# A change to a kernel

A Trainium2 kernel in Tile. Each change is traced through the code before it is run; then its result is given, and at the end why.

## The kernel

This version passes the check below. Lines that stand in the diff are not repeated here, as marked.

~~~python
from contextlib import ExitStack
import numpy as np
import concourse.bacc as bacc
import concourse.bass as bass
import concourse.tile as tile
from concourse import mybir
from concourse._compat import with_exitstack
from concourse.bass_utils import run_bass_kernel_spmd
# ... lines 9 to 14 stand in the diff
AF = mybir.ActivationFunctionType
ALU = mybir.AluOpType
AX = mybir.AxisListType
P = 128
C = 256
CK = C // P
BLK = 512
TT = BLK // P
D0 = 64
NH = 16
DK = 16
HG = 4
NG = NH // HG
# ... lines 28 to 33 stand in the diff
    tc: tile.TileContext,
    x_in: bass.AP,
    wqk0T: bass.AP,
    bqk0: bass.AP,
    wv0T: bass.AP,
    bv0: bass.AP,
    wo0T: bass.AP,
    bo0: bass.AP,
    wfT: bass.AP,
    bf: bass.AP,
    wqkv1T: bass.AP,
    wo1T: bass.AP,
    wrT: bass.AP,
    wkT: bass.AP,
    wvT: bass.AP,
    mu: bass.AP,
    cosd: bass.AP,
    sind: bass.AP,
    out: bass.AP,
):
    nc = tc.nc
    B, T, _ = x_in.shape
# ... lines 56 to 62 stand in the diff
    pav = ctx.enter_context(tc.tile_pool(name="pav", bufs=2, space=PSUM))
    ident = const.tile([P, P], F32, name="ident")
    make_identity(nc, ident)
    ident_b = const.tile([P, P], BF16, name="ident_b")
    make_identity(nc, ident_b)
    ident_h = const.tile([P, P], F16, name="ident_h")
    make_identity(nc, ident_h)
    mask_b = const.tile([P, P], BF16, name="mask_b")
    make_causal_mask(nc, mask_b, mask_val=NEG)
    maskT_b = const.tile([P, P], BF16, name="maskT_b")
    nc.gpsimd.memset(maskT_b, 0.0)
    nc.gpsimd.affine_select(
# ... lines 75 to 80 stand in the diff
        return t
    def load_row(ap, name, cols):
        t = const.tile([P, cols], F32, name=name)
        nc.sync.dma_start(t, ap.partition_broadcast(P))
        return t
    def load_x(b, qb):
        t = work.tile([P, TT, C], F32, tag="x", name=f"x_{b}_{qb}", bufs=3)
        nc.sync.dma_start(
            t, x_in[b, qb * BLK : (qb + 1) * BLK, :].rearrange("(t p) c -> p t c", p=P)
        )
# ... lines 91 to 99 stand in the diff
    bf_bc = load_row(bf, "bf_bc", C)
    wo0 = const.tile([D0 + 1, C + 1], F32, name="wo0")
    nc.gpsimd.memset(wo0, 0.0)
    nc.gpsimd.memset(wo0[D0 : D0 + 1, C : C + 1], 1.0)
    nc.sync.dma_start(wo0[:D0, :C], wo0T)
    wqkv1 = load_w(wqkv1T, "wqkv1", 3 * C)
    wo1 = load_w(wo1T, "wo1", C)
    wr = load_w(wrT, "wr", C)
    wk = load_w(wkT, "wk", C)
    wv = load_w(wvT, "wv", C)
    mu_sb = const.tile([P, 2, CK], F32, name="mu_sb")
    nc.sync.dma_start(mu_sb, mu)
    omu_sb = const.tile([P, 2, CK], F32, name="omu_sb")
    nc.vector.tensor_scalar(omu_sb, mu_sb, -1.0, 1.0, ALU.mult, ALU.add)
    cos_sb = const.tile([P, T // P, DK // 2], F32, name="cos_sb")
    nc.sync.dma_start(cos_sb, cosd)
    sin_sb = const.tile([P, T // P, DK // 2], F32, name="sin_sb")
    nc.sync.dma_start(sin_sb, sind)
    nsin_sb = const.tile([P, T // P, DK // 2], F32, name="nsin_sb")
# ... lines 119 to 125 stand in the diff
    )
    nc.vector.tensor_scalar(wcf, wcf, 448.0, -448.0, ALU.min, ALU.max)
    nc.vector.tensor_scalar(
        wce.bitcast(I32), wcf.bitcast(I32), 0x7F800000, None, ALU.bitwise_and
    )
    nc.vector.tensor_scalar(wcm, wce, 2.0**-6, 1.5 * 2.0**20, ALU.max, ALU.mult)
    nc.vector.tensor_tensor(wcf, wcf, wcm, ALU.add)
# ... lines 133 to 169 stand in the diff
            for t in range(TT):
                nc.tensor.transpose(
                    pt[:, k, t * P : (t + 1) * P], src[:, t, k * P : (k + 1) * P], ident
# ... lines 173 to 269 stand in the diff
                    nc.scalar.activation(pT[:, j, c0:], sc[:, j, c0:], AF.Exp, scale=D0**-0.5)
            return pT, c0s
        def weighted(kts, pT, c0s):
            for j, (kt, c0) in enumerate(zip(kts, c0s)):
                nc.tensor.matmul(
                    av[: D0 + 1, c0:], v0[kt // TT][:, kt % TT, :], pT[:, j, c0:],
# ... lines 276 to 289 stand in the diff
                o = po[:, t - t0, :]
                nc.tensor.matmul(
                    o[:, : C + 1], cx[:, t * P : (t + 1) * P], wo0, start=True, stop=True
                )
                rs = small.tile([P, 1], F32, tag="rs0", name=f"rs_{tag}_{t}")
                nc.vector.reciprocal(rs, o[:, C : C + 1])
# ... lines 296 to 477 stand in the diff
        nc.vector.tensor_tensor(
# ... lines 479 to 502 stand in the diff
                nc.vector.scalar_tensor_tensor(
# ... lines 504 to 509 stand in the diff
            for k in range(CK):
                nc.tensor.matmul(
                    pk[:, d, :], wk[:, k, d * P : (d + 1) * P], xk[:, k, :],
                    start=(k == 0), stop=(k == CK - 1),
                )
# ... lines 515 to 525 stand in the diff
        nc.vector.tensor_tensor(sg, po.rearrange("p a n -> p (a n)"), sg, ALU.mult)
        xf = x.rearrange("p t c -> p (t c)")
        nc.gpsimd.tensor_tensor(xf, xf, sg, ALU.add)
# ... lines 529 to 546 stand in the diff
    )
    ang = np.outer(np.arange(T, dtype=np.float32), theta.astype(np.float32))
    lay = lambda a: np.ascontiguousarray(
        a.astype(np.float32).reshape(T // P, P, DK // 2).transpose(1, 0, 2)
    )
    return lay(np.cos(ang)), lay(np.sin(ang))
def kernel(**inputs):
    a = {n: np.asarray(v) for n, v in inputs.items()}
    x = a["L0_attn_y_all"]
    B, T, _ = x.shape
    cos, sin = _rope_tables(T)
    def T_(*names):
        return np.concatenate([a[n].T for n in names], axis=1)
# ... lines 560 to 567 stand in the diff
        "bo0": a["L0_attn_bo"],
        "wfT": T_("L0_ffn_weight"),
        "bf": a["L0_ffn_bias"],
        "wqkv1T": T_("L1_attn_W_Q", "L1_attn_W_K", "L1_attn_W_V"),
        "wo1T": T_("L1_attn_W_O"),
        "wrT": T_("L1_ffn_W_r"),
        "wkT": T_("L1_ffn_W_k"),
        "wvT": T_("L1_ffn_W_v"),
        "mu": np.stack([cols(a["L1_ffn_mu_r"]), cols(a["L1_ffn_mu_k"])], axis=1),
        "cosd": cos,
        "sind": sin,
    }
    nc = bacc.Bacc("TRN2", target_bir_lowering=False, num_devices=1)
    arrays, args = {}, []
    for name, v in given.items():
        v = np.ascontiguousarray(v)
        arrays[f"in_{name}"] = v
        args.append(
            nc.dram_tensor(
                f"in_{name}", v.shape, mybir.dt.from_np(v.dtype), kind="ExternalInput"
            ).ap()
        )
    args.append(nc.dram_tensor("out_y", (B, T, C), F32, kind="ExternalOutput").ap())
    with tile.TileContext(nc) as tc:
        seq_kernel(tc, *args)
    r = run_bass_kernel_spmd(nc, [arrays], core_ids=[0])
    return r.results[0]["out_y"]
~~~

## The check

Each version is built for the chip and then run in the instruction-level simulator with its race detector on. The run must end, and the outputs must be finite and agree with the reference within bounds. A version can fail by a data race, a semaphore race, a deadlock, NaN or inf, wrong values, a read of memory that it has not written, or a refusal by the build. The simulator fills memory that was never written with NaN and refuses most reads of bytes that still belong to an earlier tile. Tile gives a tile its slot at its first write; tiles of one tag take their slots in the order in which the code first writes them, while other ready work may be reordered; a deadlock over slots is found when the kernel is built. The race detector takes semaphore waits and drains, with what follows from them, as order. Queue order serves between TensorE's matmuls and transposes, except in the row-tile case below; on another engine it does not order a compute instruction's write after an earlier compute instruction's read, whatever the distance. It also counts as data races, when nothing orders them, two engines on one PSUM bank and 32-partition quadrant, reads included; two matmuls from different row tiles of one tiling mode into one bank and quadrant; and two Pool instructions in which different Q7 cores both read or both write the same 16 partitions, the cores being counted from each operand's start partition. A wait on an engine's compute instruction covers its earlier compute instructions. Most reads of SBUF or PSUM bytes last written under another tensor's name are refused, padding included.

## Change 1, to the kernel above

~~~diff
--- before.py
+++ after.py
@@ -9,6 +9,7 @@
 from concourse.masks import make_causal_mask, make_identity
 F32 = mybir.dt.float32
 F16 = mybir.dt.float16
+F32R = mybir.dt.float32r
 BF16 = mybir.dt.bfloat16
 FP8 = mybir.dt.float8e4
 I32 = mybir.dt.int32
@@ -28,6 +29,29 @@
 SLOT = 32
 LN_EPS = 1e-5
 NEG = -1e30
+W2, W4, PT = 8, 5, 4
+def weave(main, *sides):
+    gen, n = main
+    done = [0] * len(sides)
+    live = [True] * len(sides)
+    step = 0
+    for _ in gen:
+        step += 1
+        for i, (g, m, over) in enumerate(sides):
+            want = -(-m * step // max(over, 1))
+            while live[i] and done[i] < want:
+                try:
+                    next(g)
+                except StopIteration:
+                    live[i] = False
+                done[i] += 1
+    for i, (g, _, _) in enumerate(sides):
+        if live[i]:
+            for _ in g:
+                pass
+def chain(*gens):
+    for g in gens:
+        yield from g
 @with_exitstack
 def seq_kernel(
     ctx: ExitStack,
@@ -56,7 +80,7 @@
     NB = T // BLK
     PSUM = bass.MemoryType.PSUM
     const = ctx.enter_context(tc.tile_pool(name="const", bufs=1))
-    kv = ctx.enter_context(tc.tile_pool(name="kv", bufs=NB))
+    kv = ctx.enter_context(tc.tile_pool(name="kv", bufs=NB + 1))
     work = ctx.enter_context(tc.tile_pool(name="work", bufs=2))
     small = ctx.enter_context(tc.tile_pool(name="small", bufs=4))
     ps = ctx.enter_context(tc.tile_pool(name="ps", bufs=3, space=PSUM))
@@ -75,6 +99,8 @@
         out=maskT_b, in_=maskT_b, pattern=[[1, P]], compare_op=ALU.is_ge,
         fill=NEG, base=0, channel_multiplier=-1,
     )
+    mhalf = const.tile([P, TT], F32, name="mhalf")
+    nc.gpsimd.memset(mhalf, -0.5)
     def load_w(ap, name, cols):
         t = const.tile([P, CK, cols], F32, name=name)
         nc.sync.dma_start(t, ap.rearrange("(k p) n -> p k n", p=P))
@@ -91,9 +117,9 @@
         return t
     order = [(b, qb) for b in range(B) for qb in range(NB)]
     xs = {order[0]: load_x(*order[0])}
-    wqk0 = load_w(wqk0T, "wqk0", 2 * D0)
+    wqk0 = load_w(wqk0T, "wqk0", 4 * D0)
     wv0 = load_w(wv0T, "wv0", D0)
-    bqk = const.tile([P, 1], F32, name="bqk")
+    bqk = const.tile([P, 2], F32, name="bqk")
     nc.sync.dma_start(bqk, bqk0)
     bv_bc = load_row(bv0, "bv_bc", D0)
     bo_bc = load_row(bo0, "bo_bc", C)
@@ -119,7 +145,7 @@
     nc.vector.tensor_scalar_mul(nsin_sb, sin_sb, -1.0)
     wf16 = const.tile([P, CK, C], F16, name="wf16")
     wcf, wce, wcm = (
-        work.tile([P, CK * C], F32, tag="w2", name=f"wc{i}", bufs=6) for i in range(3)
+        work.tile([P, CK * C], F32, tag="w2", name=f"wc{i}", bufs=W2) for i in range(3)
     )
     nc.sync.dma_start(
         wcf.rearrange("p (k n) -> p k n", k=CK), wfT.rearrange("(k p) n -> p k n", p=P)
@@ -133,37 +159,42 @@
     nc.vector.tensor_tensor(
         wf16.rearrange("p k n -> p (k n)"), wcf, wcm, ALU.subtract
     )
-    NPAD = 2
     pads = []
-    for i in range(NPAD):
-        t = const.tile([P, 2 * NH, SLOT], F32, name=f"pad{i}")
-        nc.gpsimd.memset(t, 0.0)
-        nc.gpsimd.memset(t[:, NH:, DK : DK + 1], 1.0)
+    for i in range(3):
+        t = const.tile([P, TT, HG, SLOT], F32R, name=f"pad{i}")
+        nc.gpsimd.memset(t.bitcast(F32), 0.0)
         pads.append(t)
+    ones = const.tile([P, P], F32R, name="ones")
+    nc.gpsimd.memset(ones.bitcast(F32), 0.0)
+    for h in range(HG):
+        nc.gpsimd.memset(ones[h * SLOT : h * SLOT + 2, :].bitcast(F32), 1.0)
     def sc_tile(name, dtype=F32):
         return ps.tile([P, 2, BLK], dtype, tag="sc", name=name)
+    def bank(name):
+        return pav.tile([P, BLK], F32, tag="av", name=name)
+    def half(name, dtype=F32):
+        return work.tile([P, BLK], dtype, tag="w2", name=name, bufs=W2)
     def layernorm(x, dst, tag):
         mv = small.tile([P, TT, 2], F32, tag="mv", name=f"mv_{tag}")
         for t in range(TT):
             st = small.tile([P, 6], F32, tag="st", name=f"st_{tag}_{t}")
             nc.vector.bn_stats(st, x[:, t, :])
             nc.vector.bn_aggr(mv[:, t, :], st)
+            if t == 1:
+                yield
         v = small.tile([P, TT], F32, tag="v", name=f"v_{tag}")
-        nc.vector.tensor_scalar_add(v, mv[:, :, 1], LN_EPS)
-        s = small.tile([P, TT], F32, tag="s", name=f"s_{tag}")
-        nc.scalar.activation(s, v, AF.Sqrt)
+        nc.gpsimd.tensor_scalar(v, mv[:, :, 1], LN_EPS, None, ALU.add)
         y = small.tile([P, TT], F32, tag="y", name=f"y_{tag}")
-        nc.vector.reciprocal(y, s)
-        a = small.tile([P, TT], F32, tag="a", name=f"a_{tag}")
-        nc.vector.tensor_tensor(a, v, y, ALU.mult)
-        nc.vector.tensor_tensor(a, a, y, ALU.mult)
-        nc.vector.tensor_scalar(a, a, -0.5, 1.5, ALU.mult, ALU.add)
-        nc.vector.tensor_tensor(y, y, a, ALU.mult)
+        nc.gpsimd.tensor_tensor(y, v, mhalf, ALU.pow)
+        yield
         for t in range(TT):
             nc.vector.tensor_scalar(
                 dst[:, t, :], x[:, t, :], mv[:, t, 0:1], y[:, t : t + 1],
                 ALU.subtract, ALU.mult, saturate=False,
             )
+            if t == 1:
+                yield
+        yield
     def transposed(src, dst, tag):
         pt = sc_tile(f"pt_{tag}")
         for k in range(CK):
@@ -173,97 +204,113 @@
                 )
         nc.vector.tensor_copy(dst[:, 0, :], pt[:, 0, :])
         nc.scalar.copy(dst[:, 1, :], pt[:, 1, :])
+        yield
     def w4(name, dtype=F32):
-        return work.tile([P, CK * BLK], dtype, tag="w4", name=name, bufs=6)
+        return work.tile([P, CK * BLK], dtype, tag="w4", name=name, bufs=W4)
     def w4n(name):
         return w4(name).rearrange("p (t c) -> p t c", t=TT)
     def w4t(name):
         return w4(name).rearrange("p (k n) -> p k n", k=CK)
-    def norm_t(x, tag):
-        xn = w4n(f"xn_{tag}")
-        layernorm(x, xn, tag)
-        xT = w4t(f"xT_{tag}")
-        transposed(xn, xT, tag)
-        return xT
     def token_mm(dst, lhsT, w, t):
         for k in range(CK):
             nc.tensor.matmul(
                 dst, lhsT[:, k, t * P : (t + 1) * P], w[:, k, :],
                 start=(k == 0), stop=(k == CK - 1),
             )
+    def shift_rows(nm, pad, heads, name):
+        hi, lo = pad[:, :, :heads, 0], pad[:, :, :heads, 1]
+        nc.vector.tensor_copy(hi, nm)
+        nc.vector.tensor_tensor(lo, nm, hi.bitcast(F32), ALU.subtract)
+        pt = bank(f"pt_{name}")
+        for t in range(TT):
+            nc.tensor.transpose(
+                pt[:, t * P : (t + 1) * P],
+                pad[:, t, :, :].rearrange("p h s -> p (h s)").bitcast(F32), ident,
+            )
+        sh = work.tile([P, BLK], F32R, tag="sh", name=name, bufs=3)
+        nc.scalar.copy(sh, pt)
+        return sh
     kT0, v0 = {}, {}
     def l0_attention(b, qb, x):
         tag = f"a0_{b}_{qb}"
-        xT = norm_t(x, tag)
+        xn = w4n(f"xn_{tag}")
+        yield from layernorm(x, xn, tag)
+        for t in range(TT):
+            nc.gpsimd.tensor_tensor(x[:, t, :], x[:, t, :], bo_bc, ALU.add)
+        xT = w4t(f"xT_{tag}")
+        yield from transposed(xn, xT, tag)
         pq = sc_tile(f"pq_{tag}")
-        for k in range(CK):
-            nc.tensor.matmul(
-                pq[:, 0, :], wqk0[:, k, :], xT[:, k, :], start=(k == 0), stop=(k == CK - 1)
-            )
-        for t in range(TT):
-            token_mm(pq[:, 1, t * D0 : (t + 1) * D0], xT, wv0, t)
-        qT = work.tile([P, BLK], F32, tag="qT0", name=f"qT_{tag}", bufs=1)
-        kT = kv.tile([P, BLK], F32, tag="kT0", name=f"kT_{tag}")
-        nc.gpsimd.memset(qT[D0:, :], 0.0)
-        nc.gpsimd.memset(kT[D0:, :], 0.0)
-        nc.vector.tensor_scalar_add(qT[:D0, :], pq[:D0, 0, :], bqk[:D0, :])
-        nc.vector.tensor_scalar_add(kT[:D0, :], pq[D0:, 0, :], bqk[D0:, :])
-        nc.gpsimd.memset(kT[D0 : D0 + 1, :], 1.0)
-        va = kv.tile([P, TT, D0 + 1], F32, tag="v0", name=f"v_{tag}")
+        for i in range(2):
+            for k in range(CK):
+                nc.tensor.matmul(
+                    pq[:, i, :], wqk0[:, k, i * P : (i + 1) * P], xT[:, k, :],
+                    start=(k == 0), stop=(k == CK - 1),
+                )
+        qh = half(f"qh_{tag}", F32R)
+        nc.scalar.activation(qh, pq[:, 0, :], AF.Identity, bias=bqk[:, 0:1])
+        ql = half(f"ql_{tag}", F32R)
+        nc.vector.scalar_tensor_tensor(
+            ql, pq[:, 0, :], bqk[:, 0:1], qh.bitcast(F32), ALU.add, ALU.subtract
+        )
+        kT = kv.tile([P, BLK], F32R, tag="kT0", name=f"kT_{tag}", bufs=NB)
+        nc.scalar.activation(kT, pq[:, 1, :], AF.Identity, bias=bqk[:, 1:2])
+        nc.vector.scalar_tensor_tensor(
+            kT[D0:, :], pq[D0:, 1, :], bqk[D0:, 1:2], kT[D0:, :].bitcast(F32),
+            ALU.add, ALU.subtract,
+        )
+        yield
+        pv = bank(f"pv_{tag}")
+        for t in range(TT):
+            token_mm(pv[:, t * D0 : (t + 1) * D0], xT, wv0, t)
+        va = kv.tile([P, TT, D0 + 1], F32, tag="v0", name=f"v_{tag}", bufs=NB)
         nc.vector.tensor_tensor(
             va[:, :, :D0],
-            pq[:, 1, : TT * D0].rearrange("p (t d) -> p t d", t=TT),
+            pv[:, : TT * D0].rearrange("p (t d) -> p t d", t=TT),
             bv_bc[:, None, :].to_broadcast([P, TT, D0]),
             ALU.add,
         )
         nc.gpsimd.memset(va[:, :, D0 : D0 + 1], 1.0)
         kT0[qb], v0[qb] = kT, va
+        yield
         mx = small.tile([P, TT, NB], F32, tag="mx0", name=f"mx_{tag}")
         for t in range(TT):
             for kb0 in range(0, qb + 1, 2):
                 sc = sc_tile(f"m_{tag}_{t}_{kb0}")
                 for kb in range(kb0, min(kb0 + 2, qb + 1)):
                     w = BLK if kb < qb else (t + 1) * P
-                    nc.tensor.matmul(
-                        sc[:, kb - kb0, :w], qT[:, t * P : (t + 1) * P], kT0[kb][:, :w],
-                        start=True, stop=(kb < qb),
-                    )
+                    for q in (qh, ql):
+                        nc.tensor.matmul(
+                            sc[:, kb - kb0, :w], q[:, t * P : (t + 1) * P], kT0[kb][:, :w],
+                            start=(q is qh), stop=(kb < qb and q is ql),
+                        )
                     if kb == qb:
                         nc.tensor.matmul(
                             sc[:, kb - kb0, w - P : w], ident_b, mask_b,
                             start=False, stop=True,
                         )
                     nc.vector.reduce_max(mx[:, t, kb : kb + 1], sc[:, kb - kb0, :w], axis=AX.X)
+                yield
         nm = small.tile([P, TT], F32, tag="nm0", name=f"nm_{tag}")
         nc.vector.tensor_reduce(nm, mx[:, :, : qb + 1], AX.X, ALU.max, negate=True)
-        pm = pav.tile([P, BLK], F32, tag="av", name=f"pm_{tag}")
-        for t in range(TT):
-            nc.tensor.matmul(
-                pm[D0 : D0 + 1, t * P : (t + 1) * P], nm[:, t : t + 1], ident,
-                start=True, stop=True,
-            )
-        nc.vector.tensor_copy(qT[D0 : D0 + 1, :], pm[D0 : D0 + 1, :])
-        av = pav.tile([P, BLK], F32, tag="av", name=f"av_{tag}")
+        sh = shift_rows(nm[:, :, None], pads[2], 1, f"sh_{tag}")
+        yield
+        av = bank(f"av_{tag}")
         nkt = (qb + 1) * TT
-        steps = []
-        for kt in range(0, nkt, 2):
-            steps.append((kt, kt + 1))
         def weights(kts):
             sc = sc_tile(f"s_{tag}_{kts[0]}")
-            pT = work.tile([P, 2, BLK], F32, tag="pT", name=f"p_{tag}_{kts[0]}", bufs=4)
+            pT = work.tile([P, 2, BLK], F32, tag="pT", name=f"p_{tag}_{kts[0]}", bufs=PT)
             c0s = [max(kt - qb * TT, 0) * P for kt in kts]
             for j, (kt, c0) in enumerate(zip(kts, c0s)):
-                nc.tensor.matmul(
-                    sc[:, j, c0:],
-                    kT0[kt // TT][:, (kt % TT) * P : (kt % TT + 1) * P],
-                    qT[:, c0:],
-                    start=True, stop=(kt < qb * TT),
-                )
-                if kt >= qb * TT:
+                keys = kT0[kt // TT][:, (kt % TT) * P : (kt % TT + 1) * P]
+                nc.tensor.matmul(sc[:, j, c0:], keys, qh[:, c0:], start=True, stop=False)
+                nc.tensor.matmul(sc[:, j, c0:], keys, ql[:, c0:], start=False, stop=False)
+                last = kt < qb * TT
+                nc.tensor.matmul(sc[:, j, c0:], ones, sh[:, c0:], start=False, stop=last)
+                if not last:
                     nc.tensor.matmul(
                         sc[:, j, c0 : c0 + P], ident_b, maskT_b, start=False, stop=True
                     )
-            if c0s[-1] == 0:
+            if kts[0] < qb * TT:
                 nc.scalar.activation(pT, sc, AF.Exp, scale=D0**-0.5)
             else:
                 for j, c0 in enumerate(c0s):
@@ -276,14 +323,17 @@
                     start=(kt == 0), stop=(kt == nkt - 1),
                 )
         last = None
-        for kts in steps:
+        for kt in range(0, nkt, 2):
+            kts = (kt, kt + 1)
             now = (kts, *weights(kts))
             if last is not None:
                 weighted(*last)
             last = now
+            yield
         weighted(*last)
-        cx = work.tile([D0 + 1, BLK], F32, tag="w2", name=f"cx_{tag}", bufs=6)
+        cx = half(f"cx_{tag}")[: D0 + 1, :]
         nc.scalar.copy(cx, av[: D0 + 1, :])
+        yield
         for t0 in range(0, TT, 2):
             po = sc_tile(f"po_{tag}_{t0}")
             for t in (t0, t0 + 1):
@@ -296,182 +346,219 @@
                 nc.vector.scalar_tensor_tensor(
                     x[:, t, :], o[:, :C], rs, x[:, t, :], ALU.mult, ALU.add
                 )
-                nc.gpsimd.tensor_tensor(x[:, t, :], x[:, t, :], bo_bc, ALU.add)
+            yield
     def l0_ffn(b, qb, x):
         tag = f"f0_{b}_{qb}"
         q8 = work.tile([P, TT, C], FP8, tag="q8", name=f"q8_{tag}", bufs=1)
-        layernorm(x, q8, tag)
-        qh = work.tile([P, TT, C], F16, tag="qh", name=f"qh_{tag}", bufs=1)
+        yield from layernorm(x, q8, tag)
+        qh = work.tile([P, TT, C], F16, tag="w2", name=f"qh_{tag}", bufs=W2)
         nc.gpsimd.tensor_copy(qh, q8)
+        for t in range(TT):
+            nc.gpsimd.tensor_tensor(x[:, t, :], x[:, t, :], bf_bc, ALU.add)
+        yield
         pt = sc_tile(f"pt_{tag}", F16)
         for k in range(CK):
             for t in range(TT):
                 nc.tensor.transpose(
                     pt[:, k, t * P : (t + 1) * P], qh[:, t, k * P : (k + 1) * P], ident_h
                 )
-        qhT = work.tile([P, CK, BLK], F16, tag="qhT", name=f"qhT_{tag}", bufs=1)
+        qhT = work.tile([P, CK, BLK], F16, tag="w2", name=f"qhT_{tag}", bufs=W2)
         nc.vector.tensor_copy(qhT, pt)
-        for t in range(TT):
-            nc.gpsimd.tensor_tensor(x[:, t, :], x[:, t, :], bf_bc, ALU.add)
+        yield
         po = sc_tile(f"po_{tag}")
         for t in range(TT):
             token_mm(po[:, t // 2, (t % 2) * C : (t % 2 + 1) * C], qhT, wf16, t)
-        oh = work.tile([P, TT * C], F16, tag="oh", name=f"oh_{tag}", bufs=1)
+        oh = work.tile([P, TT * C], F16, tag="w2", name=f"oh_{tag}", bufs=W2)
         nc.scalar.copy(oh, po.rearrange("p a n -> p (a n)"))
         nc.gpsimd.tensor_tensor(
             x.rearrange("p t c -> p (t c)"), x.rearrange("p t c -> p (t c)"), oh, ALU.add
         )
-    kT1, v1 = {}, {}
-    pad_i = [0]
-    def l1_scores(b, qb, x):
+        yield
+    kT1, v1, q1 = {}, {}, {}
+    VW = NH * (DK + 1) + SLOT - DK - 1
+    def l1_project(b, qb, x):
         tag = f"a1_{b}_{qb}"
-        xT = norm_t(x, tag)
-        kT = kv.tile([P, NG, BLK], F32, tag="kT1", name=f"kT_{tag}")
-        va = kv.tile([P, TT, NH, SLOT], F32, tag="v1", name=f"v_{tag}")
-        nc.gpsimd.memset(va[:, :, :, DK:], 1.0)
+        xn = w4n(f"xn_{tag}")
+        yield from layernorm(x, xn, tag)
+        xT = w4t(f"xT_{tag}")
+        yield from transposed(xn, xT, tag)
+        kT = kv.tile([P, NG, BLK], F32R, tag="kT1", name=f"kT_{tag}")
+        va = kv.tile([P, TT, VW], F32, tag="v1", name=f"v_{tag}")
+        nc.gpsimd.memset(va, 1.0)
         kT1[qb], v1[qb] = kT, va
-        qT = work.tile([P, NG, BLK], F32, tag="qT1", name=f"qT_{tag}", bufs=2)
+        qs = [
+            [
+                work.tile([P, 2, BLK], F32R, tag="qT1", name=f"q{n}_{tag}_{g}", bufs=6)
+                for n in "hl"
+            ]
+            for g in range(0, NG, 2)
+        ]
+        q1[b, qb] = qs
+        H2 = DK // 2
         for t in range(TT):
             it = qb * TT + t
             cols = slice(t * P, (t + 1) * P)
             pq = sc_tile(f"pq_{tag}_{t}")
             token_mm(pq[:, 0, :], xT, wqkv1[:, :, : 2 * C], t)
             token_mm(pq[:, 1, :C], xT, wqkv1[:, :, 2 * C :], t)
+            qk = half(f"qk_{tag}_{t}")
+            nc.scalar.copy(qk, pq[:, 0, :])
             nc.scalar.copy(
-                va[:, t, :, :DK], pq[:, 1, :C].rearrange("p (h d) -> p h d", h=NH)
+                va[:, t, : NH * (DK + 1)].rearrange("p (h d) -> p h d", h=NH)[:, :, :DK],
+                pq[:, 1, :C].rearrange("p (h d) -> p h d", h=NH),
             )
-            pad = pads[pad_i[0] % NPAD]
-            pad_i[0] += 1
-            H2 = DK // 2
-            qk = pq[:, 0, :].rearrange("p (h d) -> p h d", d=H2)
-            ra = work.tile([P, 4 * NH, H2], F32, tag="w2", name=f"ra_{tag}_{t}", bufs=6)
-            nc.vector.tensor_tensor(
-                ra, qk, cos_sb[:, it : it + 1, :].to_broadcast([P, 4 * NH, H2]), ALU.mult
+            yield
+            ra = half(f"ra_{tag}_{t}")
+            nc.gpsimd.tensor_tensor(
+                ra.rearrange("p (h d) -> p h d", d=H2), qk.rearrange("p (h d) -> p h d", d=H2),
+                cos_sb[:, it : it + 1, :].to_broadcast([P, 4 * NH, H2]), ALU.mult,
             )
-            qk2 = pq[:, 0, :].rearrange("p (h z d) -> p h z d", z=2, d=H2)
-            rb = work.tile([P, 2 * NH, 2, H2], F32, tag="w2", name=f"rb_{tag}_{t}", bufs=6)
+            qk2 = qk.rearrange("p (h z d) -> p h z d", z=2, d=H2)
+            rb = half(f"rb_{tag}_{t}")
+            rb2 = rb.rearrange("p (h z d) -> p h z d", z=2, d=H2)
             for z, s in ((0, nsin_sb), (1, sin_sb)):
-                nc.vector.tensor_tensor(
-                    rb[:, :, z, :], qk2[:, :, 1 - z, :],
+                nc.gpsimd.tensor_tensor(
+                    rb2[:, :, z, :], qk2[:, :, 1 - z, :],
                     s[:, it : it + 1, :].to_broadcast([P, 2 * NH, H2]), ALU.mult,
                 )
+            qd = half(f"qd_{tag}_{t}")
             nc.gpsimd.tensor_tensor(
-                pad[:, :, :DK],
-                ra.rearrange("p (h z) d -> p h (z d)", z=2),
-                rb.rearrange("p h z d -> p h (z d)"),
+                qd.rearrange("p (h z d) -> p h z d", z=2, d=DK),
+                *(
+                    r[:, :C].rearrange("p (h d) -> p h d", d=DK)[:, :, None, :]
+                    .to_broadcast([P, NH, 2, DK])
+                    for r in (ra, rb)
+                ),
                 ALU.add,
             )
-            nc.gpsimd.memset(pad[:, :NH, DK : DK + 1], 0.0)
-            def slots(first, name):
-                pt = pav.tile([P, BLK], F32, tag="av", name=name)
-                for g in range(NG):
-                    nc.tensor.transpose(
-                        pt[:, g * P : (g + 1) * P],
-                        pad[:, first + g * HG : first + (g + 1) * HG, :].rearrange(
-                            "p h s -> p (h s)"
-                        ),
-                        ident,
-                    )
-                return pt.rearrange("p (g n) -> p g n", g=NG)
-            nc.scalar.copy(kT[:, :, cols], slots(NH, f"kt_{tag}_{t}"))
-            q0 = work.tile([P, NG, P], F32, tag="w2", name=f"q0_{tag}_{t}", bufs=6)
-            nc.scalar.copy(q0, slots(0, f"qt_{tag}_{t}"))
-            mx = small.tile([P, NB, NH], F32, tag="mx1", name=f"mx_{tag}_{t}")
+            nc.gpsimd.tensor_tensor(ra[:, C:], ra[:, C:], rb[:, C:], ALU.add)
+            kn = half(f"kn_{tag}_{t}", F32R)
+            kn2 = kn.rearrange("p (h z d) -> p h z d", z=2, d=DK)
+            rk = ra[:, C:].rearrange("p (h d) -> p h d", d=DK)
+            nc.scalar.copy(kn2[:, :, 0, :], rk)
+            nc.vector.tensor_tensor(
+                kn2[:, :, 1, :], rk, kn2[:, :, 0, :].bitcast(F32), ALU.subtract
+            )
+            yield
+            pk = bank(f"pk_{tag}_{t}")
+            for g in range(NG):
+                nc.tensor.transpose(
+                    pk[:, g * P : (g + 1) * P], kn[:, g * P : (g + 1) * P].bitcast(F32), ident
+                )
+            nc.scalar.copy(kT[:, :, cols], pk.rearrange("p (g n) -> p g n", g=NG))
+            pt = bank(f"pt_{tag}_{t}")
+            for g in range(NG):
+                nc.tensor.transpose(
+                    pt[:, g * P : (g + 1) * P], qd[:, g * P : (g + 1) * P], ident
+                )
+            for g, (qh, ql) in enumerate(qs):
+                src = pt[:, 2 * g * P : 2 * (g + 1) * P].rearrange("p (g n) -> p g n", g=2)
+                nc.scalar.copy(qh[:, :, cols], src)
+                nc.vector.tensor_tensor(
+                    ql[:, :, cols], src, qh[:, :, cols].bitcast(F32), ALU.subtract
+                )
+            yield
+    shifts = {}
+    def l1_maxima(b, qb, g):
+        tag = f"m1_{b}_{qb}_{g}"
+        qh, ql = (q[:, g % 2, :] for q in q1[b, qb][g // 2])
+        mx = small.tile([P, TT, HG, NB], F32, tag="mx1", name=f"mx_{tag}")
+        for t in range(TT):
+            cols = slice(t * P, (t + 1) * P)
             for kb in range(qb + 1):
                 w = BLK if kb < qb else (t + 1) * P
-                for g in range(NG):
-                    scs = [sc_tile(f"m_{tag}_{t}_{kb}_{g}_{i}") for i in range(2)]
+                scs = [sc_tile(f"m_{tag}_{t}_{kb}_{i}") for i in range(2)]
+                for q in (qh, ql):
                     for h in range(HG):
                         r = slice(h * SLOT, (h + 1) * SLOT)
                         nc.tensor.matmul(
-                            scs[h // 2][:, h % 2, :w], q0[r, g, :], kT1[kb][r, g, :w],
-                            start=True, stop=(kb < qb),
+                            scs[h // 2][:, h % 2, :w], q[r, cols], kT1[kb][r, g, :w],
+                            start=(q is qh), stop=(kb < qb and q is ql),
                         )
-                    if kb == qb:
-                        for h in range(HG):
-                            nc.tensor.matmul(
-                                scs[h // 2][:, h % 2, w - P : w], ident_b, mask_b,
-                                start=False, stop=True,
-                            )
-                    for i in range(2):
-                        h0 = g * HG + 2 * i
-                        nc.vector.reduce_max(
-                            mx[:, kb, h0 : h0 + 2], scs[i][:, :, :w], axis=AX.X
+                if kb == qb:
+                    for h in range(HG):
+                        nc.tensor.matmul(
+                            scs[h // 2][:, h % 2, w - P : w], ident_b, mask_b,
+                            start=False, stop=True,
                         )
-            nc.vector.tensor_reduce(
-                pad[:, :NH, DK], mx[:, : qb + 1, :].rearrange("p k h -> p h k"),
-                AX.X, ALU.max, negate=True,
-            )
-            nc.scalar.copy(qT[:, :, cols], slots(0, f"qs_{tag}_{t}"))
-        return qT
-    def l1_context(b, qb, x, qT):
-        tag = f"c1_{b}_{qb}"
+                for i in range(2):
+                    nc.vector.reduce_max(
+                        mx[:, t, 2 * i : 2 * i + 2, kb], scs[i][:, :, :w], axis=AX.X
+                    )
+                yield
+        nm = small.tile([P, TT, HG], F32, tag="nm1", name=f"nm_{tag}")
+        nc.vector.tensor_reduce(nm, mx[:, :, :, : qb + 1], AX.X, ALU.max, negate=True)
+        shifts[b, qb, g] = shift_rows(nm, pads[g % 2], HG, f"sh_{tag}")
+        yield
+    def l1_context(b, qb, g, cn):
+        tag = f"c1_{b}_{qb}_{g}"
+        qh, ql = (q[:, g % 2, :] for q in q1[b, qb][g // 2])
+        sh = shifts.pop((b, qb, g))
         nkt = (qb + 1) * TT
-        cn = w4n(f"cn_{tag}")
-        for g in range(NG):
-            av = pav.tile([P, BLK], F32, tag="av", name=f"av_{tag}_{g}")
-            def weights(kt):
-                c0 = max(kt - qb * TT, 0) * P
-                kcols = slice((kt % TT) * P, (kt % TT + 1) * P)
-                scs = [sc_tile(f"s_{tag}_{g}_{kt}_{i}") for i in range(2)]
+        av = bank(f"av_{tag}")
+        def weights(kt):
+            c0 = max(kt - qb * TT, 0) * P
+            kcols = slice((kt % TT) * P, (kt % TT + 1) * P)
+            scs = [sc_tile(f"s_{tag}_{kt}_{i}") for i in range(2)]
+            for i in range(3):
                 for h in range(HG):
                     r = slice(h * SLOT, (h + 1) * SLOT)
                     nc.tensor.matmul(
-                        scs[h // 2][:, h % 2, c0:], kT1[kt // TT][r, g, kcols],
-                        qT[r, g, c0:], start=True, stop=(kt < qb * TT),
+                        scs[h // 2][:, h % 2, c0:],
+                        ones[r, :] if i == 2 else kT1[kt // TT][r, g, kcols],
+                        sh[r, c0:] if i == 2 else (qh, ql)[i][r, c0:],
+                        start=(i == 0), stop=(i == 2 and kt < qb * TT),
                     )
-                if kt >= qb * TT:
-                    for h in range(HG):
-                        nc.tensor.matmul(
-                            scs[h // 2][:, h % 2, c0 : c0 + P], ident_b, maskT_b,
-                            start=False, stop=True,
-                        )
-                pTs = []
-                for i in range(2):
-                    pT = work.tile(
-                        [P, 2, BLK], F32, tag="pT", name=f"p_{tag}_{g}_{kt}_{i}", bufs=4
-                    )
-                    nc.scalar.activation(
-                        pT[:, :, c0:], scs[i][:, :, c0:], AF.Exp, scale=DK**-0.5
-                    )
-                    pTs.append(pT)
-                return pTs, c0
-            def weighted(kt, pTs, c0):
+            if kt >= qb * TT:
                 for h in range(HG):
                     nc.tensor.matmul(
-                        av[h * SLOT : (h + 1) * SLOT, c0:],
-                        v1[kt // TT][:, kt % TT, g * HG + h, :],
-                        pTs[h // 2][:, h % 2, c0:],
-                        start=(kt == 0), stop=(kt == nkt - 1),
+                        scs[h // 2][:, h % 2, c0 : c0 + P], ident_b, maskT_b,
+                        start=False, stop=True,
                     )
-            last = None
-            for kt in range(nkt):
-                now = (kt, *weights(kt))
-                if last is not None:
-                    weighted(*last)
-                last = now
-            weighted(*last)
-            cs = work.tile([P, BLK], F32, tag="w2", name=f"cs_{tag}_{g}", bufs=6)
-            nc.vector.tensor_copy(cs, av)
-            pt = pav.tile([P, BLK], F32, tag="av", name=f"pt_{tag}_{g}")
-            for t in range(TT):
-                nc.tensor.transpose(
-                    pt[:, t * P : (t + 1) * P], cs[:, t * P : (t + 1) * P], ident
-                )
-            nat = pt.rearrange("p (t h s) -> p t h s", t=TT, h=HG)
-            rs = small.tile([P, TT, HG], F32, tag="rs1", name=f"rs_{tag}_{g}")
-            nc.vector.reciprocal(rs, nat[:, :, :, DK])
-            for t in range(TT):
-                nc.vector.tensor_tensor(
-                    cn[:, t, g * HG * DK : (g + 1) * HG * DK].rearrange(
-                        "p (h d) -> p h d", h=HG
-                    ),
-                    nat[:, t, :, :DK],
-                    rs[:, t, :, None].to_broadcast([P, HG, DK]),
-                    ALU.mult,
-                )
+            pTs = []
+            for i in range(2):
+                pT = work.tile(
+                    [P, 2, BLK], F32, tag="pT", name=f"p_{tag}_{kt}_{i}", bufs=PT
+                )
+                nc.scalar.activation(pT[:, :, c0:], scs[i][:, :, c0:], AF.Exp, scale=DK**-0.5)
+                pTs.append(pT)
+            return pTs, c0
+        def weighted(kt, pTs, c0):
+            for h in range(HG):
+                at = (g * HG + h) * (DK + 1)
+                nc.tensor.matmul(
+                    av[h * SLOT : (h + 1) * SLOT, c0:],
+                    v1[kt // TT][:, kt % TT, at : at + SLOT],
+                    pTs[h // 2][:, h % 2, c0:],
+                    start=(kt == 0), stop=(kt == nkt - 1),
+                )
+        last = None
+        for kt in range(nkt):
+            now = (kt, *weights(kt))
+            if last is not None:
+                weighted(*last)
+            last = now
+            yield
+        weighted(*last)
+        cs = half(f"cs_{tag}")
+        nc.scalar.copy(cs, av)
+        pt = bank(f"pt_{tag}")
+        for t in range(TT):
+            nc.tensor.transpose(pt[:, t * P : (t + 1) * P], cs[:, t * P : (t + 1) * P], ident)
+        nat = pt.rearrange("p (t h s) -> p t h s", t=TT, h=HG)
+        rs = small.tile([P, TT, HG], F32, tag="rs1", name=f"rs_{tag}")
+        nc.vector.reciprocal(rs, nat[:, :, :, DK])
+        nc.vector.tensor_tensor(
+            cn[:, :, g * HG * DK : (g + 1) * HG * DK].rearrange("p t (h d) -> p t h d", h=HG),
+            nat[:, :, :, :DK],
+            rs[:, :, :, None].to_broadcast([P, TT, HG, DK]),
+            ALU.mult,
+        )
+        yield
+    def l1_output(b, qb, x, cn):
+        tag = f"o1_{b}_{qb}"
         cT = w4t(f"cT_{tag}")
-        transposed(cn, cT, tag)
+        yield from transposed(cn, cT, tag)
         po = sc_tile(f"po_{tag}")
         for t in range(TT):
             token_mm(po[:, t // 2, (t % 2) * C : (t % 2 + 1) * C], cT, wo1, t)
@@ -479,24 +566,26 @@
             x.rearrange("p t c -> p (t c)"), po.rearrange("p a n -> p (a n)"),
             x.rearrange("p t c -> p (t c)"), ALU.add,
         )
+        yield
     before = {}
     def l1_ffn(b, qb, x):
         tag = f"f1_{b}_{qb}"
         xn = w4n(f"xn_{tag}")
-        layernorm(x, xn, tag)
-        xs_ = work.tile([P, CK, BLK + 1], F32, tag="xs", name=f"xs_{tag}")
+        yield from layernorm(x, xn, tag)
+        xs_ = work.tile([P, CK, BLK + 1], F32, tag="xs", name=f"xs_{tag}", bufs=1)
         if qb == 0:
             nc.gpsimd.memset(xs_[:, :, 0:1], 0.0)
         else:
-            nc.gpsimd.tensor_copy(xs_[:, :, 0:1], before[0][:, :, BLK : BLK + 1])
-        before[0] = xs_
+            nc.gpsimd.tensor_copy(xs_[:, :, 0:1], before[0])
         cur = xs_[:, :, 1:]
-        transposed(xn, cur, tag)
+        yield from transposed(xn, cur, tag)
+        before[0] = small.tile([P, CK, 1], F32, tag="before", name=f"before_{tag}", bufs=2)
+        nc.gpsimd.tensor_copy(before[0], xs_[:, :, BLK : BLK + 1])
         mixed = []
         for i in range(2):
             m = w4t(f"mix_{tag}_{i}")
             for k in range(CK):
-                tm = work.tile([P, BLK], F32, tag="w2", name=f"tm_{tag}_{i}_{k}", bufs=6)
+                tm = half(f"tm_{tag}_{i}_{k}")
                 nc.scalar.activation(
                     tm, xs_[:, k, :BLK], AF.Copy, scale=omu_sb[:, i, k : k + 1]
                 )
@@ -504,6 +593,7 @@
                     m[:, k, :], cur[:, k, :], mu_sb[:, i, k : k + 1], tm, ALU.mult, ALU.add
                 )
             mixed.append(m)
+            yield
         xr, xk = mixed
         pk = sc_tile(f"pk_{tag}")
         for d in range(CK):
@@ -515,11 +605,13 @@
         ka = w4t(f"ka_{tag}")
         nc.scalar.activation(ka, pk, AF.Relu)
         nc.gpsimd.tensor_tensor(ka, ka, ka, ALU.mult)
+        yield
         pr = sc_tile(f"pr_{tag}")
         for t in range(TT):
             token_mm(pr[:, t // 2, (t % 2) * C : (t % 2 + 1) * C], xr, wr, t)
         sg = w4n(f"sg_{tag}").rearrange("p t c -> p (t c)")
         nc.scalar.activation(sg, pr.rearrange("p a n -> p (a n)"), AF.Sigmoid)
+        yield
         po = sc_tile(f"po_{tag}")
         for t in range(TT):
             token_mm(po[:, t // 2, (t % 2) * C : (t % 2 + 1) * C], ka, wv, t)
@@ -529,18 +621,56 @@
         nc.sync.dma_start(
             out[b, qb * BLK : (qb + 1) * BLK, :].rearrange("(t p) c -> p t c", p=P), x
         )
-    def first(i):
-        x = xs[order[i]]
-        l0_attention(*order[i], x)
-        l0_ffn(*order[i], x)
-        return l1_scores(*order[i], x)
+        yield
+    def before_scores(i):
+        b, qb = order[i]
+        if i > 0:
+            xs[b, qb] = load_x(b, qb)
+        x = xs[b, qb]
+        return chain(l0_attention(b, qb, x), l0_ffn(b, qb, x), l1_project(b, qb, x)), (
+            30 + TT * (qb // 2 + 1) + 2 * (qb + 1)
+        )
+    def n_maxima(i):
+        return TT * (order[i][1] + 1) + 1
+    def n_context(i):
+        return TT * (order[i][1] + 1) + 1
+    N = len(order)
+    for _ in before_scores(0)[0]:
+        pass
+    for _ in l1_maxima(*order[0], 0):
+        pass
+    ending = None
     for i, (b, qb) in enumerate(order):
-        if i + 1 < len(order):
-            xs[order[i + 1]] = load_x(*order[i + 1])
         x = xs[b, qb]
-        qT = first(i)
-        l1_context(b, qb, x, qT)
-        l1_ffn(b, qb, x)
+        cn = w4n(f"cn_{b}_{qb}")
+        total = NG * n_context(i)
+        if i + 1 < N:
+            coming, n_coming = before_scores(i + 1)
+        for g in range(NG):
+            sides = []
+            if g + 1 < NG:
+                sides.append((l1_maxima(b, qb, g + 1), n_maxima(i), n_context(i)))
+                if i + 1 < N:
+                    sides.append((take(coming, n_coming // 3 + 1), n_coming // 3 + 1, n_context(i)))
+                if ending is not None:
+                    sides.append((take(ending, 6), 6, n_context(i)))
+            elif i + 1 < N:
+                for _ in coming:
+                    pass
+                sides.append((l1_maxima(*order[i + 1], 0), n_maxima(i + 1), n_context(i)))
+            weave((l1_context(b, qb, g, cn), n_context(i)), *sides)
+        if ending is not None:
+            for _ in ending:
+                pass
+        ending = chain(l1_output(b, qb, x, cn), l1_ffn(b, qb, x))
+    for _ in ending:
+        pass
+def take(gen, n):
+    for _ in range(n):
+        try:
+            yield next(gen)
+        except StopIteration:
+            return
 def _rope_tables(T):
     theta = np.float32(1.0) / np.float32(10000.0) ** (
         np.arange(0, DK, 2, dtype=np.float32) / np.float32(DK)
@@ -560,8 +690,10 @@
     cols = lambda v: v.reshape(CK, P).T
     given = {
         "x": x,
-        "wqk0T": T_("L0_attn_Wq", "L0_attn_Wk"),
-        "bqk0": np.concatenate([a["L0_attn_bq"], a["L0_attn_bk"]])[:, None],
+        "wqk0T": T_("L0_attn_Wq", "L0_attn_Wq", "L0_attn_Wk", "L0_attn_Wk"),
+        "bqk0": np.stack(
+            [np.concatenate([a[n], a[n]]) for n in ("L0_attn_bq", "L0_attn_bk")], axis=1
+        ),
         "wv0T": T_("L0_attn_Wv"),
         "bv0": a["L0_attn_bv"],
         "wo0T": T_("L0_attn_Wo"),
~~~

### Trace

1. Hunks in order.
- `F32R` is added, with the constants `W2, W4, PT = 8, 5, 4` and the helpers `weave` and `chain`.
- The `kv` pool goes from NB to NB + 1 buffers. `mhalf` is new, and `wqk0` and `bqk` double.
- Three F32R pads of [P, TT, HG, SLOT] and a `ones` matrix replace the old pads. The helpers `bank` (tag "av", 2 slots) and `half` (tag "w2", 8 slots) appear.
- `layernorm` uses Pool `pow`. Many functions become generators with `yield`.
- L0 attention uses high/low F32R parts and `shift_rows` (tag "sh", 3 slots). The F16 tiles of the L0 FFN move to tag "w2".
- `l1_scores` splits into `l1_project` and `l1_maxima`. Rope moves to Pool, `q1` is keyed by (b, qb), and `v1` is packed to VW columns.
- `l1_context` runs per group g. `l1_output` is split off, and `l1_ffn` keeps a small `before` tile.
- The main loop weaves context of block i, maxima of g + 1, the front of block i + 1 and the ending of block i - 1.

2. PSUM size and row tiles. `ps` holds 3 tiles of 2 banks and `pav` holds 2 of one bank, so 8 banks are used. In `l1_maxima`, head h writes `scs[h // 2][:, h % 2, :w]`, one bank per head. The qh and ql matmuls of a head share one row tile, and the mask matmul that follows spans all rows, which is another tiling mode. In `l1_context` the `ones[r, :]` matmul uses the same rows r as the keys. Within one tile, no bank sees two row tiles of one mode.

3. L0 arithmetic. `wqk0` duplicates Wq, so `qh` and `ql` hold q twice. `kT[:D0]` holds the rounded keys and `kT[D0:]` their remainder, rewritten in place with each element read at its own place. One tensor input is in PSUM and the rest in SBUF from partition 64, which is legal. `ones` has rows 0-1, 32-33, 64-65 and 96-97 set, and `pads[2]` fills only h = 0, so only rows 0 and 1 of `sh` contribute: hi plus lo of minus the max. The sum is right.

4. Pool. Do the rope instructions touch PSUM? They read `qk`, a `half` tile copied out by ScalarE, so no. All their operands start at partition 0, so the cores agree. `memset(ones[32:34])` does come from another core than the whole-tile memset, but the write-after-write is on one tile, which Tile tracks. `wo0` has the same shape of dependency, and both memsets there are printed.

5. Is `ones`, written through `.bitcast(F32)` and read as F32R, acceptable to the builder? The value 1.0 is exact. The Trainium skill does not say whether a rounded producer is demanded, so this stays a small open risk.

6. v1 packing. VW = 16 * 17 + 15 = 287. The last head starts at 255 and takes 32 columns, ending at 287. Column DK of each head keeps the memset 1.0, because only `:DK` is copied over it. The extra columns are finite and land in rows that `nat[:, :, :, :DK]` skips. In bounds.

7. Slots of "av". Context holds one bank for its whole run, and L0 `av` can hold the other across yields. When does `shift_rows` in the maxima ask for a third? For g < 3 its count equals `n_context`, so it comes at step n, after the main's `nc.scalar.copy(cs, av)` frees one. At g = 3 the coming chain has been run out. For "pT", context may want 5 tiles with 4 slots when L0 is in between, but the earlier `weighted` depends on nothing that waits, so it may be reordered ahead. No cycle follows.

8. Slots of "qT1". Four per block, six slots: the next block's first pair takes 5 and 6, and its second pair needs pair 0 of this block, last used in context g = 1. Yields of `before_scores` at qb = 0: attention 17, FFN 7, project 17, so 41. `n_coming` is 36, and each third is 13. The first q write comes in yield 32, within the third take (27 to 39), at g = 2. Pair 0 is done by then.

9. Names across batches. `q1[b, qb]` and `shifts[b, qb, g]` carry the batch. Does `kT1`? The line is `kT1[qb], v1[qb] = kT, va`, and readers use `kT1[kb]` and `kT1[kt // TT]`, looked up when the generator reaches them. For i = (b, NB - 1) the next block is (b + 1, 0), so its project rebinds entry 0. The old order projected a block only after the previous block's context, so this could not clash there. Now `coming` runs inside the previous block's groups.

10. Hand run with NB = 4, block (0, 3), next (1, 0), group g = 2. `n_context` and `n_maxima` are both 17. The coming chain takes 13 over 17 steps, `want` = ceil(13 * step / 17).
- Step 4 gives want 4, which is yield 30: `l1_project` of (1, 0) runs `kT1[0], v1[0] = kT, va`. At this point `va` has its memset, and `kT` has had no write.
- The maxima of (0, 3, 3) make one unit per step, t outer and kb inner, so step 5 is t = 1, kb = 0. It reads `kT1[0][r, 3, :512]`, now the tile of batch 1.
- The first write of that tile, `nc.scalar.copy(kT[:, :, cols], ...)`, comes in yield 32, reached at step 7 (13 * 7 / 17 = 5.35, want 6).
So the matmul reads a tile that nothing has written. In the same step `weighted` for kt = 3 reads `v1[0][:, 3, ...]`, which holds only the memset 1.0.

11. Other NB. With NB = 2, `n_context` is 9. The rebind falls in step 3 and the first 128 columns are written in step 4. Step 5 (t = 2, kb = 0) reads 512 columns, of which 384 have no write. With NB = 1, step 2 reaches the t = 0 write and step 3 reads 384 columns of the new tile, 256 of them unwritten. The failure does not depend on NB.

12. Does it need more than one batch? Yes: with B = 1 each qb is bound once. B comes from `x_in.shape` and is not printed. The diff raises the pool to NB + 1 yet pins `kT0` and `v0` at `bufs=NB`. A kT1 slot beyond NB has a use only where a next batch's tile lives beside NB tiles of the current one, so the printed code points to B of at least 2. The L0 tables `kT0` and `v0` are safe: `l0_attention` of a block completes before the next one begins in `chain` order.

13. Remaining places. x has 3 slots and at most blocks i - 1, i and i + 1 are live. `xs_` with one buffer is safe because `before[0]` is copied out after the transposes. `bo` and `bf` are added to x only after the layernorm that reads it.

14. Weighing. The one fault followed to its end is the rebinding of `kT1[0]` and `v1[0]` while the last block of the previous batch still reads them. It first shows as a matmul over keys that have not been written, ahead of the finite wrong values that group 3 would give. It is certain on every schedule if there is more than one batch. The forecast is a read of unwritten memory, with a pass left only for a single batch.

Verdict before the run: it reads memory that it has not written, or goes out of bounds (chance of passing: 17 in 100).

### Result

The version read memory that it had not written, or went out of bounds.

~~~text
RuntimeError: Attempt to read data for sbuf tensor kT_a1_1_0_7888 (id: 772) accessed memory that's uninitialized
~~~

## Trying a fix

Steps 9 and 10 of the trace found this fault. The tile named `kT_a1_1_0` is batch 1, block 0, bound by `kT1[qb], v1[qb] = kT, va` under the previous batch's readers. Keys carrying the batch, as `q1` and `shifts` have, are needed at both tables and all their readers.

~~~diff
--- before.py
+++ after.py
@@ -386,5 +386,5 @@
         va = kv.tile([P, TT, VW], F32, tag="v1", name=f"v_{tag}")
         nc.gpsimd.memset(va, 1.0)
-        kT1[qb], v1[qb] = kT, va
+        kT1[b, qb], v1[b, qb] = kT, va
         qs = [
             [
@@ -473,5 +473,5 @@
                         r = slice(h * SLOT, (h + 1) * SLOT)
                         nc.tensor.matmul(
-                            scs[h // 2][:, h % 2, :w], q[r, cols], kT1[kb][r, g, :w],
+                            scs[h // 2][:, h % 2, :w], q[r, cols], kT1[b, kb][r, g, :w],
                             start=(q is qh), stop=(kb < qb and q is ql),
                         )
@@ -506,5 +506,5 @@
                     nc.tensor.matmul(
                         scs[h // 2][:, h % 2, c0:],
-                        ones[r, :] if i == 2 else kT1[kt // TT][r, g, kcols],
+                        ones[r, :] if i == 2 else kT1[b, kt // TT][r, g, kcols],
                         sh[r, c0:] if i == 2 else (qh, ql)[i][r, c0:],
                         start=(i == 0), stop=(i == 2 and kt < qb * TT),
@@ -529,5 +529,5 @@
                 nc.tensor.matmul(
                     av[h * SLOT : (h + 1) * SLOT, c0:],
-                    v1[kt // TT][:, kt % TT, at : at + SLOT],
+                    v1[b, kt // TT][:, kt % TT, at : at + SLOT],
                     pTs[h // 2][:, h % 2, c0:],
                     start=(kt == 0), stop=(kt == nkt - 1),
~~~

Each reader now finds its own batch's tiles. NB + 1 slots hold one batch and block 0 of the next; block 1 of the next batch reuses a slot only after the old batch's last context. `kT0` and `v0` need no batch, since L0 attention runs block after block. No space is added. The longer tile lifetimes could expose a slot deadlock, and later wrong values or a race may have been hidden, but a pass is likely. Chance of passing: 83 in 100.

The patched version passed the check.

The run confirms that giving both tables and all their readers a batch key removes the unwritten read, and that the build and simulator find no further fault; the patched version was not run on a chip. The patch cures the fault. It adds no wait of its own and gives up none of the weaving. `kT0` and `v0` need no mending, since one block's L0 attention ends before the next one's begins. No hunk was tested alone.

## Why change 1 failed

The rule is Python's late lookup: a generator that reads a dictionary gets whatever tile is bound there when it reaches the line. Tile tracks the tiles that the instructions name, so a read of the newly bound tile, traced ahead of its first write, has no write to wait for.

The passing kernel had the same key, but its loop ran `first(i)` only after the previous block's `l1_context`.

A chip would be harmed (not run): batch 0's maxima of group 3 would be taken over stale bytes, then its context of group 3 would attend to batch 1's keys and values.

The trace in hindsight. The trace's forecast was right. Step 9 found the unkeyed dictionary, and step 10 decided the case. Its counts hold: 17 + 7 + 5 + 1 = 30 for the rebinding, 32 for the first write, and takes of 36 // 3 + 1 = 13. With 17 steps, yield 30 falls in step 4 and yield 32 in step 7.

Step 11's counts hold too, but an earlier read is missing: with NB = 2, `weights(3)` in step 4 already reads columns 384 to 511 of the new tile, and with NB = 1 `weights(2)` in step 3 reads columns 256 to 383 ahead of the maxima. NB is not printed, and the message does not name the reader.

Step 12 inferred B from the pool size; the tile's name settles it. Step 5's doubt about the F32R bitcast is settled for the build and simulator only. Step 7's closing on "pT" rested on a guess about reordering; the failing version was built and the patched version ran to its end, so no deadlock over slots was found in either.

To carry over. When a serial loop is turned into interleaved generators, check each dictionary that one stage fills and another reads late: its key must tell an entry that is still to be read from any entry that can be bound before that read, here by the batch. Taking the tiles out of the dictionary before the rebinding would serve as well. A table whose readers all finish before the rebinding, as those of `kT0` do, needs neither.
